# A change to a kernel

A Trainium2 kernel in raw Bass. Each change is traced through the code before it is run; then its result is given, and at the end why.

## The inputs

The reference program's inputs, by name, type and shape:

~~~text
L0_attn_x: float32 [16, 1024, 256]
L0_attn_Wq: float32 [128, 128]
L0_attn_Wk: float32 [128, 128]
L0_attn_Wv: float32 [128, 128]
L0_attn_Wo: float32 [256, 128]
L0_attn_bo: float32 [256]
L0_ffn_cn_w1: float32 [256, 256]
L0_ffn_cn_b1: float32 [256]
L0_ffn_cn_w2: float32 [256, 128]
L0_ffn_cn_b2: float32 [128]
L0_ffn_cn_w3: float32 [128, 64]
L0_ffn_cn_b3: float32 [64]
L0_ffn_cn_w4: float32 [64, 1]
L0_ffn_cn_b4: float32 [1]
L0_ffn_gc_w1: float32 [256, 128]
L0_ffn_gc_b1: float32 [128]
L0_ffn_gc_w2: float32 [128, 64]
L0_ffn_gc_b2: float32 [64]
L0_ffn_gc_w3: float32 [64, 1]
L0_ffn_gc_b3: float32 [1]
L0_ffn_adaptive_range: float32 [1]
~~~

## The kernel

This version passes the check below. Parts that the changes do not touch are left out, as marked.

~~~python
from contextlib import ExitStack
import concourse.bass as bass
from concourse import mybir
F32 = mybir.dt.float32
BF16 = mybir.dt.bfloat16
ACT = mybir.ActivationFunctionType
ALU = mybir.AluOpType
AX = mybir.AxisListType
P = 128
BANK = 512
EPS = 1e-5
TWO_ONES = 1.0 + 16256 * 2.0 ** -23
TERMS = [(0, 0), (0, 1), (0, 2), (1, 0), (1, 1), (2, 0)]
class Queue:
    def __init__(self):
        self.items, self.seen, self.last = [], {}, None
    def wait(self, *marks):
        for mark in marks:
            if mark is None:
                continue
            sem, value = mark
            if self.seen.get(id(sem), 0) < value:
                self.seen[id(sem)] = value
                self.items.append(lambda e, s=sem.sem, v=value: e.wait_ge(s, v))
    def do(self, emit, sem=None, by=1):
        if sem is None:
            self.items.append(emit)
            return None
        sem.value += by
        self.items.append(lambda e: emit(e).then_inc(sem.sem, by))
        self.last = (sem, sem.value)
        return self.last
# ... lines 33 to 35 left out
def attention_ffn_program(nc, a):
    N, S, E = a["x"].shape
    D = E // 2
    H = 16
    DH = D // H
    HP = H // 2
    NT = S // P
    NH = S // BANK
    TPH = BANK // P
    NG = H // 4
    ROWS = DH * len(TERMS)
    MROWS = 3
# ... lines 48 to 50 left out
    out_dram = a["out"].rearrange("n (p t) e -> n p t e", p=P)
    with ExitStack() as ctx:
        def sb(name, shape, dt=F32):
            return ctx.enter_context(nc.sbuf_tensor(name, shape, dt))
        def counter(name):
            return Counter(ctx.enter_context(nc.semaphore(name)))
        scoresT_ps = ctx.enter_context(nc.psum_tensor("scoresT_ps", [P, 4 * BANK], F32))
        max_ps = ctx.enter_context(nc.psum_tensor("max_ps", [P, 2 * BANK], F32))
        heads_ps = ctx.enter_context(nc.psum_tensor("heads_ps", [P, BANK], F32))
        misc_ps = ctx.enter_context(nc.psum_tensor("misc_ps", [P, BANK], F32))
        XS = 2
        x_in = sb("x_in", [P, NT, E])
        x_sb = sb("x_sb", [P, XS, NT, E])
        q_rows = sb("q_rows", [P, 2, HP, S], BF16)
        k_rows = sb("k_rows", [P, 2, HP, S], BF16)
        q_pad = sb("q_pad", [P, 2, 2, 2, BANK], BF16)
        q_pad_max = sb("q_pad_max", [P, 2, 2, BANK], BF16)
        v_sb = sb("v_sb", [P, 2, NT, H, DH + 2])
        NP = 2
        p_sb = sb("p_sb", [P, NP, 4, BANK])
        couple = sb("couple", [P, 4, BANK])
        headsT = sb("headsT", [P, NH, NG, BANK])
        parts = sb("parts", [P, 2, 3, S], BF16)
        tok = sb("tok", [P, NT, D])
        feat = sb("feat", [P, S])
        y_sb = sb("y_sb", [P, NT, E])
        y_flat = y_sb[:, :, :].rearrange("p t e -> p (t e)")
        proj_sb = [y_flat[:, 0:BANK], y_flat[:, BANK:2 * BANK]]
        rest_sb = [y_flat[:, 2 * BANK:3 * BANK], y_flat[:, 3 * BANK:4 * BANK]]
        state = sb("state", [P, 2, S])
        wq, wk, wv = sb("wq", [P, D]), sb("wk", [P, D]), sb("wv", [P, D])
        wo = sb("wo", [P, E])
        bo = sb("bo", [P, E])
        w1, w2, w3 = sb("w1", [P, 2, E]), sb("w2", [P, 2, D]), sb("w3", [P, D // 2])
        g1, g2 = sb("g1", [P, 2, D]), sb("g2", [P, D // 2])
        b1, b2, b3 = sb("b1", [P, 2]), sb("b2", [P, 1]), sb("b3", [D // 2, 1])
        gb1, gb2 = sb("gb1", [P, 1]), sb("gb2", [D // 2, 1])
        w4, g3 = sb("w4", [D // 2, 1]), sb("g3", [D // 2, 1])
        w4_all, g3_all = sb("w4_all", [D // 2, P]), sb("g3_all", [D // 2, P])
        b4, gb3, ar = sb("b4", [P, 1]), sb("gb3", [P, 1]), sb("ar", [P, 1])
        b4_half, gb3_half = sb("b4_half", [P, 1]), sb("gb3_half", [P, 1])
        ones = sb("ones", [D // 2, P])
        ident = sb("ident", [P, P])
        sign = sb("sign", [P, 1])
        tenth = sb("tenth", [P, 1])
        ar_token = sb("ar_token", [P, 1])
        ar_global = sb("ar_global", [P, 1])
        shift = sb("shift", [P, 1])
        MU = 2 * 2 * TPH
        max_parts = sb("max_parts", [P, 2, 2, MU])
        max_all = sb("max_all", [P, MU])
        max_rest = sb("max_rest", [P, MU])
        max_split = sb("max_split", [P, 2 * 2, MROWS, TPH], BF16)
        neg_rows = sb("neg_rows", [MROWS * MU, P], BF16)
        ident_bf = sb("ident_bf", [P, P], BF16)
        stats = sb("stats", [P, NT, 6])
        moments = sb("moments", [P, NT, 2])
        rstd = sb("rstd", [P, NT])
        offset = sb("offset", [P, NT])
        minus_half = sb("minus_half", [P, NT])
        recip = sb("recip", [P, H])
        sums = sb("sums", [P, 2, NH])
        mean_g = sb("mean_g", [P, 2])
        hg1, hg2, tg = sb("hg1", [P, 1]), sb("hg2", [D // 2, 1]), sb("tg", [P, 1])
        c_w = counter("weights_loaded")
# ... lines 116 to 122 stand in the diff
        c_st = counter("scoresT_done")
        c_pv = counter("pv_done")
        c_mm = counter("max_scores_done")
        c_mi = counter("misc_mm_done")
        c_ff = counter("ffn_mm_done")
        c_exp = counter("exp_done")
        c_act = counter("act_misc_done")
        c_red = counter("max_taken")
        c_dve = counter("dve_misc_done")
        c_pool = counter("pool_done")
        c_pad = counter("q_padded")
        pe, act, dve, pool, sp = Queue(), Queue(), Queue(), Queue(), Queue()
        def load(dst, src):
            return sp.do(lambda e: e.dma_start(dst, src), c_w, 16)
        def load_x_in(b, *free):
            sp.wait(*free)
            loaded_in[b] = sp.do(lambda e: e.dma_start(x_in[:, :, :], x_dram[b]), c_xin, 16)
        def load_x(b):
            slot = b % XS
            if b >= XS:
                sp.wait(stored[b - XS])
            loaded[b] = sp.do(lambda e: e.dma_start(x_sb[:, slot, :, :], x_dram[b]), c_x[slot], 16)
        loaded_in, loaded, stored = {}, {}, {}
# ... lines 146 to 155 left out
        load(g1[:, :, :], a["g1"].rearrange("(k p) n -> p k n", p=P))
        load(g2[:, :], a["g2"])
# ... lines 158 to 161 left out
        load(b3[:, :], a["b3"].rearrange("(p k) -> p k", k=1))
        load(gb1[:, :], a["gb1"].rearrange("(p k) -> p k", k=1))
        load(gb2[:, :], a["gb2"].rearrange("(p k) -> p k", k=1))
        load(b4[:, :], a["b4"].partition_broadcast(P))
        load(gb3[:, :], a["gb3"].partition_broadcast(P))
        weights = load(ar[:, :], a["ar"].partition_broadcast(P))
        m = pool.do(lambda e: e.memset(ident[:, :], 0.0), c_set_p)
        pool.wait(m)
        ident_set = pool.do(lambda e: e.affine_select(
            out=ident[:, :], in_=ident[:, :], compare_op=ALU.not_equal, fill=1.0, base=0,
            pattern=[[-1, P]], channel_multiplier=1), c_set_p)
        pool.wait(ident_set)
        pool.do(lambda e: e.tensor_copy(ident_bf[:, :], ident[:, :]), c_set_p)
        m = pool.do(lambda e: e.memset(minus_half[:, :], -0.5), c_set_p)
        m = pool.do(lambda e: e.memset(v_sb[:, :, :, :, DH:DH + 1], 1.0), c_set_p)
        ones_rows = lambda side: k_rows[64 * side + 32:64 * side + 64, :, :, :].rearrange(
            "p s h n -> p (s h n)").bitcast(F32)
        pool.wait(m)
        rows_set = pool.do(lambda e: e.memset(ones_rows(0), TWO_ONES), c_set_p)
# ... lines 181 to 196 stand in the diff
            dve.do(lambda e: e.tensor_scalar(gb3_half[:, :], gb3[:, :], 0.5, None, ALU.mult))
            dve.do(lambda e: e.tensor_scalar(tenth[:, :], sign[:, :], 0.1, None, ALU.mult))
            dve.do(lambda e: e.tensor_scalar(ar_token[:, :], sign[:, :], ar[:, 0:1], 0.3, ALU.mult, ALU.mult))
            derived = dve.do(lambda e: e.tensor_scalar(ar_global[:, :], sign[:, :], ar[:, 0:1], 0.7,
                                                       ALU.mult, ALU.mult), c_set)
            heads_free[0] = derived
# ... lines 203 to 210 stand in the diff
        v_ready, v_read = {}, {}
        main_end = {}
# ... lines 213 to 251 stand in the diff
            ready = yield from normalize(lambda t: tok[:, t, :], lambda t: x_in[:, t, 0:D], ready, st["tok"])
            if b + 1 < N:
# ... lines 254 to 278 stand in the diff
                    st["proj"][h] = m
                    yield from pause(3)
                    dve.wait(m)
                    m = dve.do(lambda e, mid=mid, rest=rest: e.tensor_copy(mid, rest), c_dve)
                    pool.wait(m)
                    st["rest"][h] = parts_ready = pool.do(
                        lambda e, mid=mid, lo=lo, rest=rest: e.tensor_tensor(lo, rest, mid, ALU.subtract), c_pool)
                    yield
            st["y"] = parts_ready
            return feat_ready, parts_ready
# ... lines 289 to 326 stand in the diff
                yield from pause(2)
# ... lines 328 to 362 stand in the diff
            ready = normalized[b]
# ... lines 364 to 407 stand in the diff
            for i, (h, g, side) in enumerate(sides):
                ready, u = ahead, (h * NG + g) % 2
                if i + 1 < len(sides):
                    ahead = pad(*sides[i + 1])
                if side == 0:
                    dve.wait(max_parts_read.get(u))
                n = 0
                for two in range(2):
                    for qb in range(TPH):
                        for kh in range(NH):
                            bank = max_ps[:, n % 2 * BANK:(n % 2 + 1) * BANK]
                            pe.wait(ready, reduced.get(n % 2))
                            pad_read[side] = m = pe.do(lambda e, bank=bank, s=side, t=two, q=qb, k=kh, p=2 * g + two:
                                                       e.matmul(bank, q_pad_max[:, s, t, q * P:(q + 1) * P],
                                                                k_rows[:, slot, p, k * BANK:(k + 1) * BANK],
                                                                start=True, stop=True), c_mm)
                            dve.wait(m)
                            col = (side * 2 + two) * TPH + qb
                            reduced[n % 2] = dve.do(lambda e, bank=bank, k=kh, c=col, u=u: e.tensor_reduce(
                                max_parts[:, u, k, c:c + 1], bank, AX.X, ALU.max), c_red)
                            n += 1
                            if side == 1 and n == 2 * TPH * NH:
                                stream["laying"] = lay_maxima(b, h, g, reduced[(n - 1) % 2])
                                next(stream["laying"])
                            yield
        stream = dict(batch=0, units=None, laying=None, count=0)
        def take_maxima(n):
            for _ in range(n):
# ... lines 436 to 438 left out
                if stream["units"] is None and b < N and b in rows_laid:
# ... lines 440 to 446 left out
        PER_GROUP = 2 * 2 * TPH * NH
        PER_BATCH = PER_GROUP * NH * NG
        SPLIT_TIME = 4
        reduced, pad_read, max_parts_read = {}, {}, {}
        def lay_maxima(b, h, g, ready):
            u = (h * NG + g) % 2
            dve.wait(ready, st["max_split"])
            max_parts_read[u] = m = dve.do(lambda e: e.tensor_tensor(
                max_all[:, :], max_parts[:, u, 0, :], max_parts[:, u, 1, :], ALU.max), c_dve)
            by_head = lambda tile: tile[:, :].rearrange("p (s q) -> p s q", q=TPH)
            hi, mid, lo = (max_split[:, :, j, :] for j in range(MROWS))
            pool.wait(m, st["max_split_read"])
            m = pool.do(lambda e: e.tensor_copy(hi, by_head(max_all)), c_pool)
            pool.wait(m)
            m = pool.do(lambda e: e.tensor_tensor(by_head(max_rest), by_head(max_all), hi, ALU.subtract), c_pool)
            pool.wait(m)
            m = pool.do(lambda e: e.tensor_copy(mid, by_head(max_rest)), c_pool)
            pool.wait(m)
            st["max_split"] = m = pool.do(lambda e: e.tensor_tensor(lo, by_head(max_rest), mid, ALU.subtract), c_pool)
# ... lines 466 to 476 stand in the diff
                for two in range(2):
                    at, n = 64 * side + ROWS, MROWS * TPH * (2 * side + two)
                    m = sp.do(lambda e, at=at, n=n, p=2 * g + two: e.dma_start(
                        q_rows[at:at + MROWS, b % 2, p, h * BANK:(h + 1) * BANK],
                        neg_rows[n:n + MROWS * TPH, :]), c_mrows, 16)
            st["neg_rows_read"] = mrows_laid[b, h, g] = m
        step_no = [0]
        LAY_TIME = 16
        PAD_AT = 4
        def needed(b, group):
            return min(b * PER_BATCH + (group + 1) * PER_GROUP + LAY_TIME, N * PER_BATCH)
        def pace(b, pieces):
            group, piece = divmod(pieces - 1 + 3 * (NT - PAD_AT), 3 * NT)
            return max(1, -(-(needed(b, group + 1) - stream["count"]) // (3 * NT - piece)))
        def pad_unit(b, h, g):
            u = (h * NG + g) % 2
            while stream["count"] < needed(b, h * NG + g) and stream["batch"] in rows_laid:
# ... lines 494 to 500 stand in the diff
                    q_pad[r, u, s, :, :], q_rows[r, b % 2, 2 * g:2 * g + 2, h * BANK:(h + 1) * BANK]), c_pad)
        padded = {}
        def attention_steps(b):
            slot = b % 2
            todo = [(h, g, kb) for h in range(NH) for g in range(NG) for kb in range(NT)]
            last = None
            def scores(n, h, g, kb, two):
                pair = 2 * g + two
                pe.wait(padded[b, h, g], exp_mark.get((n - 1, two)), ffn_banks[0])
                for side in range(2):
                    bank = scoresT_ps[:, (2 * two + side) * BANK:(2 * two + side + 1) * BANK]
                    f = lambda e, s=side, bank=bank: e.matmul(
                        bank, k_rows[:, slot, pair, kb * P:(kb + 1) * P], q_pad[:, (h * NG + g) % 2, s, two, :],
                        start=True, stop=True)
                    m = pe.do(f, c_st if side else None)
                unit_read[0, (h * NG + g) % 2] = m
                act.wait(m, pv_mark.get(n - NP), ffn_temps[0])
                exp_mark[n, two] = act.do(lambda e: e.activation(
                    p_sb[:, n % NP, 2 * two:2 * two + 2, :].rearrange("p h n -> p (h n)"),
                    scoresT_ps[:, 2 * two * BANK:(2 * two + 2) * BANK], ACT.Exp, scale=SCALE), c_exp)
            def weigh(n, h, g, kb):
                pe.wait(exp_mark[n, 0], exp_mark[n, 1], v_ready[b])
                if kb == 0:
                    pe.wait(heads_free[0])
                for j in range(4):
                    f = lambda e, j=j: e.matmul(
                        heads_ps[32 * j:32 * j + DH + 1, :], v_sb[:, slot, kb, 4 * g + j, 0:DH + 1],
                        p_sb[:, n % NP, j, :], start=(kb == 0), stop=(kb == NT - 1))
                    m = pe.do(f, c_pv if j == 3 else None)
                pv_mark[n] = m
                if kb == NT - 1:
                    act.wait(m, headsT_read.get((b - 1, h)))
                    heads_free[0] = heads_evac[b, h] = act.do(lambda e: e.activation(
                        headsT[:, h, g, :], heads_ps[:, :], ACT.Copy), c_act)
            units = [(b, h, g) for h in range(NH) for g in range(NG)] + [(b + 1, 0, 0)]
            if (b, 0, 0) not in padded:
                pad_unit(b, 0, 0)
            for h, g, kb in todo:
                if kb == PAD_AT:
                    nxt = units[h * NG + g + 1]
                    if nxt[0] in rows_laid:
# ... lines 542 to 550 left out
                last = (n, h, g, kb)
# ... lines 552 to 554 left out
        unit_read = {}
        heads_free, ffn_banks, ffn_temps = [None], [None], [None]
        def coupling(b):
# ... lines 558 to 562 left out
            bank = lambda c, i: scoresT_ps[:, (2 * c + i) * BANK:(2 * c + i + 1) * BANK]
# ... lines 564 to 569 left out
            cols = [slice(c * BANK, (c + 1) * BANK) for c in range(NH)]
            ready = {c: [state_ready[b]] for c in range(NH)}
# ... lines 572 to 575 left out
            def first(c, m):
                pe.wait(*ready[c])
# ... lines 578 to 582 left out
            def second(c):
# ... lines 584 to 589 left out
            def third(c):
                pe.wait(hidden[c])
                mk = matmul(bank(c, 1)[0:D // 2, :], w3[:, :], h2(c), 0, 1)
                hidden[c] = gelu(h3(c), bank(c, 1)[0:D // 2, :], b3[:, 0:1], mk)
                return
                yield
            def fourth(c):
                pe.wait(hidden[c])
                mk = matmul(bank(c, 0), w4_all[:, :], h3(c), 0, 1)
                act.wait(mk, *(last_tf.get(c) or ()))
                wrote = act.do(lambda e: e.activation(tf(c), bank(c, 0), ACT.Tanh, bias=b4_half[:, 0:1],
                                                      scale=0.5), c_act)
# ... lines 602 to 604 left out
                cs = act.do(lambda e: e.activation(tf(c), tf(c), ACT.Identity, bias=shift[:, 0:1],
                                                   scale=ar_token[:, 0:1]), c_act)
# ... lines 607 to 609 left out
            def twist(c):
                pool.wait(scaled[c], tw[0])
                t1 = pool.do(lambda e: e.tensor_tensor(twist_a, tf(c), state[:, 1, cols[c]], ALU.mult), c_pool)
                dve.wait(scaled[c], tw[1])
                t2 = dve.do(lambda e: e.tensor_tensor(twist_b, tf(c), state[:, 0, cols[c]], ALU.mult), c_dve)
                last_tf[c] = [t1, t2]
            def update(c):
                A, B = state[:, 0, cols[c]], state[:, 1, cols[c]]
                pool.wait(*last_tf[c])
                u1 = pool.do(lambda e: e.tensor_tensor(A, A, twist_a, ALU.add), c_pool)
                dve.wait(*last_tf[c])
                u2 = dve.do(lambda e: e.tensor_tensor(B, B, twist_b, ALU.subtract), c_dve)
                tw[:] = [u1, u2]
                ready[c] = [u1, u2]
            def matmul(out, lhs, rhs, k, of):
                return pe.do(lambda e: e.matmul(out, lhs, rhs, start=(k == 0), stop=(k == of - 1)),
                             c_ff if k == of - 1 else None)
            def gelu(dst, src, bias, mk):
                act.wait(mk)
                return act.do(lambda e: e.activation(dst, src, ACT.Gelu, bias=bias), c_act)
            for cycle in range(3):
                for layer, room, half, step in (
                        (first(0, 0), 1, 1, update), (first(0, 1), 1, 0, None), (first(1, 0), 1, 0, None),
                        (second(0), 1, 0, None), (first(1, 1), 2, 0, None), (third(0), 1, 0, None),
                        (second(1), 1, 0, None), (fourth(0), 2, 0, None), (third(1), 2, 0, twist),
                        (fourth(1), 2, 0, update), (nothing(), 2, 1, twist)):
                    for _ in layer:
                        yield 1
                    yield room
                    if step and half in scaled:
# ... lines 640 to 646 stand in the diff
            m = dve.do(lambda e: e.tensor_tensor(mean_g[:, :], sums[:, :, 0], sums[:, :, 1], ALU.add), c_dve)
            dve.wait(m)
            g_read[b] = m
# ... lines 650 to 670 stand in the diff
                                                               ALU.mult, ALU.add), c_pool)
            yield
        def valid(b):
            return 0 <= b < N
        def take(gen, n):
            for _ in range(n):
                if next(gen, "end") == "end":
                    return False
            return True
        def nothing():
            return
            yield
        for b in range(-2, N + 2):
            kept = {}
            if valid(b - 1) and (b - 1) not in loaded:
                load_x(b - 1)
            def background(b=b, kept=kept):
                if valid(b - 2) and b < N:
                    yield from pause(3)
                    yield from finish(b - 2, y_sb, [st["y"]])
                if valid(b - 1) and b < N:
                    yield from divide_heads(b - 1, 1)
                    yield from project_out(b - 1)
                    yield from pause(3)
                    yield from transpose_state(b - 1)
                if valid(b + 2):
                    kept["qk"] = yield from project_qk(b + 2)
            back = background()
            if valid(b):
                pieces, first_half = 0, 3 * (NG * NT + 2)
                for _ in attention_steps(b):
                    pieces += 1
                    take_maxima(pace(b, pieces))
                    if not take(back, 1) and pieces > first_half and (b, 0) not in divided:
                        back = divide_heads(b, 0)
                        take(back, 1)
                take(back, 1000)
# ... lines 708 to 715 stand in the diff
            if valid(b + 2):
                lay_rows(b + 2, kept["qk"][1], main_end.get(b))
                values = project_v(b + 2, kept["qk"][0], main_end.get(b))
# ... lines 719 to 735 stand in the diff
                    take(late, 2)
                    if n % 4 == 3:
                        take(values, 1)
            take(values, 1000)
            take(late, 1000)
        for b in range(max(0, N - XS), N):
            sp.wait(stored[b])
        block = ctx.enter_context(nc.Block())
        for register, queue in ((block.sync, sp), (block.tensor, pe), (block.scalar, act), (block.vector, dve),
                                (block.gpsimd, pool)):
            @register
            def _(e, queue=queue):
                for f in queue.items:
                    f(e)
def kernel(**inputs):
    import numpy as np
    import concourse.bacc as bacc
    from concourse.bass_utils import run_bass_kernel_spmd
    arr = {k: np.asarray(v) for k, v in inputs.items()}
    by_side = lambda w: np.ascontiguousarray(w.reshape(8, 2, 8, 128).transpose(3, 1, 2, 0).reshape(128, 128))
    given = {
# ... lines 757 to 762 left out
        "g1": arr["L0_ffn_gc_w1"], "gb1": arr["L0_ffn_gc_b1"], "g2": arr["L0_ffn_gc_w2"], "gb2": arr["L0_ffn_gc_b2"],
# ... lines 764 to 775 left out
~~~

## The check

Each version is built for the chip and then run in the instruction-level simulator with its race detector on. The run must end, and the outputs must be finite and agree with the reference within bounds. A version can fail by a data race, a semaphore race, a deadlock, NaN or inf, wrong values, a read of memory that it has not written, or a refusal by the build. The simulator fills memory that was never written with NaN and refuses most reads of bytes that still belong to an earlier tile. The race detector takes semaphore waits and drains, with what follows from them, as order. Queue order serves between TensorE's matmuls and transposes, except in the row-tile case below; on another engine it does not order a compute instruction's write after an earlier compute instruction's read, whatever the distance. It also counts as data races, when nothing orders them, two engines on one PSUM bank and 32-partition quadrant, reads included; two matmuls from different row tiles of one tiling mode into one bank and quadrant; and two Pool instructions in which different Q7 cores both read or both write the same 16 partitions, the cores being counted from each operand's start partition. A wait on an engine's compute instruction covers its earlier compute instructions. Most reads of SBUF or PSUM bytes last written under another tensor's name are refused, padding included.

## Change 1, to the kernel above

~~~diff
--- before.py
+++ after.py
@@ -116,7 +116,7 @@
         c_xin = counter("x_in_loaded")
         c_x = [counter(f"x_loaded{i}") for i in range(XS)]
         c_out = [counter(f"out_stored{i}") for i in range(XS)]
-        c_rows = [counter(f"rows_laid{i}") for i in range(2)]
+        c_rows = [[counter(f"rows_laid{i}_side{s}") for s in range(2)] for i in range(2)]
         c_mrows = counter("max_rows_laid")
         c_set = counter("constants_set")
         c_set_p = counter("constants_pool")
@@ -181,16 +181,16 @@
         pool.wait(rows_set)
         sp.wait(rows_set)
         pe.wait(ident_set, weights)
+        dve.do(lambda e: e.memset(sign[0:D // 2, :], 1.0))
+        dve.do(lambda e: e.memset(sign[D // 2:D, :], -1.0))
+        dve.do(lambda e: e.memset(q_pad[:, :, :, :, :], 0.0))
+        dve.do(lambda e: e.memset(q_pad_max[:, :, :, :], 0.0))
+        dve.do(lambda e: e.memset(heads_ps[:, :], 0.0))
+        ones_set = dve.do(lambda e: e.memset(ones[:, :], 1.0), c_set)
+        def set_rows():
+            sp.wait(dve.do(lambda e: e.memset(ones_rows(1), TWO_ONES), c_set))
         def derive_constants():
-            set_rows = dve.do(lambda e: e.memset(ones_rows(1), TWO_ONES), c_set)
-            sp.wait(set_rows)
-            dve.do(lambda e: e.memset(heads_ps[:, :], 0.0))
-            dve.do(lambda e: e.memset(sign[0:D // 2, :], 1.0))
-            dve.do(lambda e: e.memset(sign[D // 2:D, :], -1.0))
-            dve.do(lambda e: e.memset(q_pad[:, :, :, :, :], 0.0))
-            dve.do(lambda e: e.memset(q_pad_max[:, :, :, :], 0.0))
-            m = dve.do(lambda e: e.memset(ones[:, :], 1.0), c_set)
-            dve.wait(m, weights)
+            dve.wait(ones_set, weights)
             dve.do(lambda e: e.tensor_scalar(w4_all[:, :], ones[:, :], w4[:, 0:1], None, ALU.mult))
             dve.do(lambda e: e.tensor_scalar(g3_all[:, :], ones[:, :], g3[:, 0:1], None, ALU.mult))
             dve.do(lambda e: e.tensor_scalar(b4_half[:, :], b4[:, :], 0.5, None, ALU.mult))
@@ -203,8 +203,9 @@
             pe.wait(derived, rows_set)
             act.wait(derived)
             pool.wait(derived)
-        st = dict(misc=None, tok=None, feat=None, y=None, state=None, parts=[None, None], proj=[None, None], rest=[None, None],
-                  mom=(), recip=None, max_split=None, max_split_read=None, neg_rows_read=None)
+        st = dict(tok=None, feat=None, y=None, state=None, proj=[None, None], rest=[None, None],
+                  mom=[(), ()], recip=None, max_split=None, max_split_read=None, neg_rows_read=None)
+        st.update({bank: None for bank in range(4)})
         exp_mark, st_mark, pv_mark, heads_evac = {}, {}, {}, {}
         headsT_read = {}
         rows_laid, mrows_laid = {}, {}
@@ -213,39 +214,53 @@
         def pause(n):
             for _ in range(n):
                 yield
+        banks = [misc_ps[:, :], max_ps[:, 0:BANK], max_ps[:, BANK:2 * BANK], heads_ps[:, :]]
+        MISC, MAX, HEADS = 0, (1, 2), 3
+        rotation = [MISC, *MAX]
         def misc_job(emits):
-            pe.wait(st["misc"])
+            rotation.append(rotation.pop(0))
+            bank = rotation[-1]
+            pe.wait(st[bank])
             for f in emits[:-1]:
-                pe.do(f)
-            return pe.do(emits[-1], c_mi)
-        def row_stats(src, ready, buf_free=None):
-            dve.wait(ready, *st["mom"])
-            for t in range(NT):
+                pe.do(lambda e, f=f: f(e, banks[bank]))
+            return bank, pe.do(lambda e: emits[-1](e, banks[bank]), c_mi)
+        def row_stats(src, ready, blocks=range(NT)):
+            of = slice(blocks[0], blocks[-1] + 1)
+            dve.wait(ready)
+            for half in {t // TPH for t in blocks}:
+                dve.wait(*st["mom"][half])
+            for t in blocks:
                 m = dve.do(lambda e, t=t: e.bn_stats(stats[:, t, :], src(t)), c_dve)
                 yield
             dve.wait(m)
-            for t in range(NT):
+            for t in blocks:
                 m = dve.do(lambda e, t=t: e.bn_aggr(moments[:, t, :], stats[:, t, :]), c_dve)
             pool.wait(m)
-            m = pool.do(lambda e: e.tensor_scalar(rstd[:, :], moments[:, :, 1], EPS, None, ALU.add), c_pool)
+            m = pool.do(lambda e: e.tensor_scalar(rstd[:, of], moments[:, of, 1], EPS, None, ALU.add), c_pool)
             pool.wait(m)
-            m = pool.do(lambda e: e.tensor_tensor(rstd[:, :], rstd[:, :], minus_half[:, :], ALU.pow), c_pool)
-            m = pool.do(lambda e: e.tensor_scalar(offset[:, :], moments[:, :, 0], -1.0, None, ALU.mult), c_pool)
+            m = pool.do(lambda e: e.tensor_tensor(rstd[:, of], rstd[:, of], minus_half[:, of], ALU.pow), c_pool)
+            m = pool.do(lambda e: e.tensor_scalar(offset[:, of], moments[:, of, 0], -1.0, None, ALU.mult), c_pool)
             pool.wait(m)
-            return pool.do(lambda e: e.tensor_tensor(offset[:, :], offset[:, :], rstd[:, :], ALU.mult), c_pool)
-        def normalize(dst, src, ready, *free):
-            pool.wait(ready, *free)
+            return pool.do(lambda e: e.tensor_tensor(offset[:, of], offset[:, of], rstd[:, of], ALU.mult), c_pool)
+        def normalize(dst, src, ready, *free, blocks=range(NT), late=False):
+            helper, c_helper, every = (dve, c_dve, 2) if late else (pool, c_pool, 4)
+            helper.wait(ready, *free)
             act.wait(ready, *free)
-            for t in range(NT):
-                if t % 4 == 0:
-                    mp = pool.do(lambda e, t=t: e.tensor_scalar(dst(t), src(t), moments[:, t, 0:1], rstd[:, t:t + 1],
-                                                                ALU.subtract, ALU.mult), c_pool)
+            for t in blocks:
+                if t % every == 0:
+                    mp = helper.do(lambda e, t=t: e.tensor_scalar(dst(t), src(t), moments[:, t, 0:1], rstd[:, t:t + 1],
+                                                                  ALU.subtract, ALU.mult), c_helper)
                 else:
                     ma = act.do(lambda e, t=t: e.activation(dst(t), src(t), ACT.Identity, bias=offset[:, t:t + 1],
                                                             scale=rstd[:, t:t + 1]), c_act)
                     yield
-            st["mom"] = [mp, ma]
+            for half in {t // TPH for t in blocks}:
+                st["mom"][half] = [mp, ma]
             return [mp, ma]
+        def add_to(xb, y, ready, late):
+            adder, c_adder = (dve, c_dve) if late else (pool, c_pool)
+            adder.wait(*ready)
+            return adder.do(lambda e: e.tensor_tensor(xb, xb, y, ALU.add), c_adder)
         def project_qk(b):
             ready = yield from row_stats(lambda t: x_in[:, t, :], loaded_in[b])
             yield from pause(3)
@@ -254,25 +269,25 @@
                 load_x_in(b + 1, *ready)
             for h in range(NH):
                 pe.wait(*ready)
-                m = misc_job([lambda e, t=t: e.transpose(misc_ps[:, t % TPH * P:(t % TPH + 1) * P], tok[:, t, :],
+                bank, m = misc_job([lambda e, ps, t=t: e.transpose(ps[:, t % TPH * P:(t % TPH + 1) * P], tok[:, t, :],
                                                          ident[:, :]) for t in range(h * TPH, (h + 1) * TPH)])
                 st["tok"] = m
                 act.wait(m, st["feat"])
-                st["misc"] = feat_ready = act.do(lambda e, h=h: e.activation(
-                    feat[:, h * BANK:(h + 1) * BANK], misc_ps[:, :], ACT.Copy), c_act)
+                st[bank] = feat_ready = act.do(lambda e, ps=banks[bank], h=h: e.activation(
+                    feat[:, h * BANK:(h + 1) * BANK], ps[:, :], ACT.Copy), c_act)
                 yield from pause(2)
             for i, w in enumerate((wq, wk)):
                 for h in range(NH):
                     cols = slice(h * BANK, (h + 1) * BANK)
                     pe.wait(feat_ready)
-                    m = misc_job([lambda e, w=w, c=cols: e.matmul(misc_ps[:, :], w[:, :], feat[:, c],
+                    bank, m = misc_job([lambda e, ps, w=w, c=cols: e.matmul(ps[:, :], w[:, :], feat[:, c],
                                                                   start=True, stop=True)])
                     st["feat"] = m
                     hi, mid, lo = (parts[:, i, j, cols] for j in range(3))
                     proj, rest = proj_sb[h], rest_sb[h]
-                    act.wait(m, st["proj"][h], st["y"], st["parts"][i])
-                    got = act.do(lambda e, proj=proj: e.activation(proj, misc_ps[:, :], ACT.Copy), c_act)
-                    st["misc"] = got = act.do(lambda e, hi=hi: e.activation(hi, misc_ps[:, :], ACT.Copy), c_act)
+                    act.wait(m, st["proj"][h], st["y"], *rows_laid.get(b - 1, ()))
+                    got = act.do(lambda e, ps=banks[bank], proj=proj: e.activation(proj, ps[:, :], ACT.Copy), c_act)
+                    st[bank] = got = act.do(lambda e, ps=banks[bank], hi=hi: e.activation(hi, ps[:, :], ACT.Copy), c_act)
                     pool.wait(got, st["rest"][h])
                     m = pool.do(lambda e, hi=hi, proj=proj, rest=rest: e.tensor_tensor(rest, proj, hi, ALU.subtract),
                                 c_pool)
@@ -289,38 +304,37 @@
         def lay_rows(b, parts_ready, *free):
             slot = b % 2
             sp.wait(parts_ready, *free)
-            for i, rows in enumerate((q_rows, k_rows)):
-                for side in range(2):
+            for side in range(2):
+                for i, rows in enumerate((q_rows, k_rows)):
                     for n, term in enumerate(TERMS):
                         at = 64 * side + DH * n
                         m = sp.do(lambda e, i=i, s=side, at=at, part=term[i], rows=rows: e.dma_start(
-                            rows[at:at + DH, slot, :, :], parts[64 * s:64 * s + 64, i, part, :]), c_rows[slot], 16)
-            rows_laid[b] = m
-            st["parts"] = [m, m]
+                            rows[at:at + DH, slot, :, :], parts[64 * s:64 * s + 64, i, part, :]), c_rows[slot][side], 16)
+                rows_laid.setdefault(b, []).append(m)
         def project_v(b, feat_ready, *free):
             for h in range(NH):
                 pe.wait(feat_ready)
-                m = misc_job([lambda e, t=t: e.matmul(misc_ps[:, t % TPH * P:(t % TPH + 1) * P],
+                bank, m = misc_job([lambda e, ps, t=t: e.matmul(ps[:, t % TPH * P:(t % TPH + 1) * P],
                                                       feat[:, t * P:(t + 1) * P], wv[:, :], start=True, stop=True)
                               for t in range(h * TPH, (h + 1) * TPH)])
                 st["feat"] = m
                 act.wait(m, *free)
-                v_ready[b] = st["misc"] = act.do(lambda e, h=h: e.activation(
+                v_ready[b] = st[bank] = act.do(lambda e, ps=banks[bank], h=h: e.activation(
                     v_sb[:, b % 2, h * TPH:(h + 1) * TPH, :, 0:DH],
-                    misc_ps[:, :].rearrange("p (t h d) -> p t h d", t=TPH, h=H), ACT.Copy), c_act)
+                    ps[:, :].rearrange("p (t h d) -> p t h d", t=TPH, h=H), ACT.Copy), c_act)
                 yield
         def divide_heads(b, h):
             for t in range(h * TPH, (h + 1) * TPH):
                 cols = slice(t % TPH * P, (t % TPH + 1) * P)
                 pe.wait(heads_evac[b, h])
-                m = misc_job([lambda e, g=g, c=cols: e.transpose(misc_ps[:, g * P:(g + 1) * P], headsT[:, h, g, c],
+                bank, m = misc_job([lambda e, ps, g=g, c=cols: e.transpose(ps[:, g * P:(g + 1) * P], headsT[:, h, g, c],
                                                                  ident[:, :]) for g in range(NG)])
                 headsT_read[b, h] = m
-                by_head = misc_ps[:, :].rearrange("p (h c) -> p h c", h=H)
+                by_head = banks[bank][:, :].rearrange("p (h c) -> p h c", h=H)
                 dve.wait(m, st["recip"])
                 m = dve.do(lambda e, v=by_head: e.reciprocal(recip[:, :], v[:, :, DH]), c_dve)
                 dve.wait(m, st["tok"])
-                st["misc"] = st["recip"] = done = dve.do(lambda e, t=t, v=by_head: e.tensor_tensor(
+                st[bank] = st["recip"] = done = dve.do(lambda e, t=t, v=by_head: e.tensor_tensor(
                     tok[:, t, :].rearrange("p (h d) -> p h d", h=H), v[:, :, 0:DH],
                     recip[:, :].unsqueeze(2).to_broadcast([P, H, DH]), ALU.mult), c_dve)
                 divided[b, h] = done
@@ -328,35 +342,36 @@
         divided = {}
         def project_out(b):
             xb = x_sb[:, b % XS, :, :]
+            late = b == N - 1
             for h in range(NH):
                 pe.wait(divided[b, h])
-                m = misc_job([lambda e, t=t: e.transpose(misc_ps[:, t % TPH * P:(t % TPH + 1) * P], tok[:, t, :],
+                bank, m = misc_job([lambda e, ps, t=t: e.transpose(ps[:, t % TPH * P:(t % TPH + 1) * P], tok[:, t, :],
                                                          ident[:, :]) for t in range(h * TPH, (h + 1) * TPH)])
                 st["tok"] = m
                 act.wait(m, st["feat"])
-                st["misc"] = feat_ready = act.do(lambda e, h=h: e.activation(
-                    feat[:, h * BANK:(h + 1) * BANK], misc_ps[:, :], ACT.Copy), c_act)
+                st[bank] = feat_ready = act.do(lambda e, ps=banks[bank], h=h: e.activation(
+                    feat[:, h * BANK:(h + 1) * BANK], ps[:, :], ACT.Copy), c_act)
                 yield from pause(2)
             for t in range(0, NT, 2):
                 pe.wait(feat_ready)
-                m = misc_job([lambda e, t=t, u=u: e.matmul(misc_ps[:, u * E:(u + 1) * E],
+                bank, m = misc_job([lambda e, ps, t=t, u=u: e.matmul(ps[:, u * E:(u + 1) * E],
                                                            feat[:, (t + u) * P:(t + u + 1) * P], wo[:, :],
                                                            start=True, stop=True) for u in range(2)])
                 st["feat"] = m
                 dve.wait(m, st["y"])
-                st["misc"] = y_ready = dve.do(lambda e, t=t: e.tensor_tensor(
-                    y_sb[:, t:t + 2, :], misc_ps[:, :].rearrange("p (u e) -> p u e", u=2),
+                st[bank] = y_ready = dve.do(lambda e, ps=banks[bank], t=t: e.tensor_tensor(
+                    y_sb[:, t:t + 2, :], ps[:, :].rearrange("p (u e) -> p u e", u=2),
                     bo[:, :].unsqueeze(1).to_broadcast([P, 2, E]), ALU.add), c_dve)
                 yield from pause(2)
             ready = yield from row_stats(lambda t: y_sb[:, t, :], y_ready)
             yield from pause(3)
-            ready = yield from normalize(lambda t: y_sb[:, t, :], lambda t: y_sb[:, t, :], ready)
-            pool.wait(*ready, loaded[b])
-            ready = pool.do(lambda e: e.tensor_tensor(xb, xb, y_sb[:, :, :], ALU.add), c_pool)
+            ready = yield from normalize(lambda t: y_sb[:, t, :], lambda t: y_sb[:, t, :], ready,
+                                         late=late)
+            ready = add_to(xb, y_sb[:, :, :], [*ready, loaded[b]], late)
             yield from pause(8)
             ready = yield from row_stats(lambda t: xb[:, t, :], ready)
             yield from pause(3)
-            ready = yield from normalize(lambda t: y_sb[:, t, :], lambda t: xb[:, t, :], ready)
+            ready = yield from normalize(lambda t: y_sb[:, t, :], lambda t: xb[:, t, :], ready, late=late)
             normalized[b] = ready
         normalized = {}
         def transpose_state(b):
@@ -364,44 +379,46 @@
             for half in range(2):
                 for h in range(NH):
                     pe.wait(*ready)
-                    m = misc_job([lambda e, t=t, f=half: e.transpose(
-                        misc_ps[:, t % TPH * P:(t % TPH + 1) * P], y_sb[:, t, f * P:(f + 1) * P], ident[:, :])
+                    bank, m = misc_job([lambda e, ps, t=t, f=half: e.transpose(
+                        ps[:, t % TPH * P:(t % TPH + 1) * P], y_sb[:, t, f * P:(f + 1) * P], ident[:, :])
                         for t in range(h * TPH, (h + 1) * TPH)])
                     st["y"] = m
                     act.wait(m, st["state"], g_read.get(b - 1))
-                    st["misc"] = state_ready[b] = act.do(lambda e, f=half, h=h: e.activation(
-                        state[:, f, h * BANK:(h + 1) * BANK], misc_ps[:, :], ACT.Copy,
+                    st[bank] = state_ready[b] = act.do(lambda e, ps=banks[bank], f=half, h=h: e.activation(
+                        state[:, f, h * BANK:(h + 1) * BANK], ps[:, :], ACT.Copy,
                         accum_out=sums[:, f, h:h + 1]), c_act)
                     yield from pause(2)
         state_ready, g_read, updated = {}, {}, {}
-        def finish(b, y_sb, last_use):
-            slot = b % XS
-            xb = x_sb[:, slot, :, :]
-            for t in range(0, NT, 2):
-                pe.wait(*updated[b])
-                m = misc_job([lambda e, t=t, u=u, f=f: e.transpose(
-                    misc_ps[:, u * E + f * P:u * E + (f + 1) * P], state[:, f, (t + u) * P:(t + u + 1) * P], ident[:, :])
+        def finish(b, y_sb, last_use, blocks=range(NT)):
+            slot, late = b % XS, b >= N - 2
+            of = slice(blocks[0], blocks[-1] + 1)
+            for t in blocks[::2]:
+                pe.wait(*updated[b, t // TPH])
+                bank, m = misc_job([lambda e, ps, t=t, u=u, f=f: e.transpose(
+                    ps[:, u * E + f * P:u * E + (f + 1) * P], state[:, f, (t + u) * P:(t + u + 1) * P], ident[:, :])
                     for u in range(2) for f in range(2)])
                 st["state"] = m
                 act.wait(m, *last_use)
-                st["misc"] = y_ready = act.do(lambda e, t=t: e.activation(
-                    y_sb[:, t:t + 2, :], misc_ps[:, :].rearrange("p (u e) -> p u e", u=2), ACT.Copy), c_act)
+                st[bank] = y_ready = act.do(lambda e, ps=banks[bank], t=t: e.activation(
+                    y_sb[:, t:t + 2, :], ps[:, :].rearrange("p (u e) -> p u e", u=2), ACT.Copy), c_act)
                 yield from pause(2)
-            ready = yield from row_stats(lambda t: y_sb[:, t, :], y_ready)
+            ready = yield from row_stats(lambda t: y_sb[:, t, :], y_ready, blocks)
             yield from pause(3)
-            ready = yield from normalize(lambda t: y_sb[:, t, :], lambda t: y_sb[:, t, :], ready)
-            pool.wait(*ready)
-            st["y"] = ready = pool.do(lambda e: e.tensor_tensor(xb, xb, y_sb[:, :, :], ALU.add), c_pool)
+            ready = yield from normalize(lambda t: y_sb[:, t, :], lambda t: y_sb[:, t, :], ready, blocks=blocks,
+                                         late=late)
+            st["y"] = ready = add_to(x_sb[:, slot, of, :], y_sb[:, of, :], ready, late)
             sp.wait(ready)
-            stored[b] = sp.do(lambda e: e.dma_start(out_dram[b], xb), c_out[slot], 16)
+            stored[b] = sp.do(lambda e: e.dma_start(out_dram[b][:, of, :], x_sb[:, slot, of, :]), c_out[slot], 16)
             yield
         def maxima(b):
             slot = b % 2
-            dve.wait(rows_laid[b])
+            if b == 0:
+                rotation[:] = [MISC]
+                reduced.update({n: st[bank] for n, bank in enumerate(MAX)})
             sides = [(h, g, side) for h in range(NH) for g in range(NG) for side in range(2)]
             def pad(h, g, side):
                 rows = slice(64 * side, 64 * side + ROWS)
-                dve.wait(pad_read.get(side))
+                dve.wait(rows_laid[b][side], pad_read.get(side))
                 return dve.do(lambda e: e.tensor_copy(
                     q_pad_max[rows, side, :, :], q_rows[rows, slot, 2 * g:2 * g + 2, h * BANK:(h + 1) * BANK]), c_pad)
             ahead = pad(*sides[0])
@@ -466,11 +483,12 @@
             for _ in range(SPLIT_TIME):
                 yield
             pe.wait(m)
-            st["max_split_read"] = m = misc_job([lambda e: e.matmul(
-                misc_ps[0:MU * MROWS, 0:P], max_split[:, :, :, :].rearrange("p s j q -> p (s j q)"), ident_bf[:, :],
+            bank, m = misc_job([lambda e, ps: e.matmul(
+                ps[0:MU * MROWS, 0:P], max_split[:, :, :, :].rearrange("p s j q -> p (s j q)"), ident_bf[:, :],
                 start=True, stop=True)])
+            st["max_split_read"] = m
             act.wait(m, st["neg_rows_read"])
-            st["misc"] = m = act.do(lambda e: e.activation(neg_rows[:, :], misc_ps[0:MU * MROWS, 0:P], ACT.Copy,
+            st[bank] = m = act.do(lambda e, ps=banks[bank]: e.activation(neg_rows[:, :], ps[0:MU * MROWS, 0:P], ACT.Copy,
                                                            scale=-1.0), c_act)
             sp.wait(m, main_end.get(b - 2))
             for side in range(2):
@@ -494,7 +512,7 @@
                 take_maxima(1)
             while (b, h, g) not in mrows_laid:
                 take_maxima(1)
-            dve.wait(rows_laid[b], mrows_laid[b, h, g], unit_read.get((0, u)))
+            dve.wait(*rows_laid[b], mrows_laid[b, h, g], unit_read.get((0, u)))
             for side in range(2):
                 rows = slice(64 * side, 64 * side + ROWS + MROWS)
                 padded[b, h, g] = dve.do(lambda e, r=rows, s=side: e.tensor_copy(
@@ -640,7 +658,8 @@
                         step(half)
                     next(gl, None)
             update(1)
-            updated[b] = [*ready[0], *ready[1]]
+            for c in range(NH):
+                updated[b, c] = ready[c]
         last_tf, shift_ready = {}, {}
         def global_net(b):
             dve.wait(state_ready[b])
@@ -650,21 +669,21 @@
             m = dve.do(lambda e: e.tensor_scalar(mean_g[:, :], mean_g[:, :], 1.0 / S, None, ALU.mult), c_dve)
             yield
             pe.wait(m)
-            m = misc_job([lambda e, k=k: e.matmul(misc_ps[:, 0:1], g1[:, k, :], mean_g[:, k:k + 1], start=(k == 0),
+            bank, m = misc_job([lambda e, ps, k=k: e.matmul(ps[:, 0:1], g1[:, k, :], mean_g[:, k:k + 1], start=(k == 0),
                                                   stop=(k == 1)) for k in range(2)])
             act.wait(m)
-            st["misc"] = m = act.do(lambda e: e.activation(hg1[:, :], misc_ps[:, 0:1], ACT.Gelu, bias=gb1[:, 0:1]), c_act)
+            st[bank] = m = act.do(lambda e, ps=banks[bank]: e.activation(hg1[:, :], ps[:, 0:1], ACT.Gelu, bias=gb1[:, 0:1]), c_act)
             yield
             pe.wait(m)
-            m = misc_job([lambda e: e.matmul(misc_ps[0:D // 2, 0:1], g2[:, :], hg1[:, :], start=True, stop=True)])
+            bank, m = misc_job([lambda e, ps: e.matmul(ps[0:D // 2, 0:1], g2[:, :], hg1[:, :], start=True, stop=True)])
             act.wait(m)
-            st["misc"] = m = act.do(lambda e: e.activation(hg2[:, :], misc_ps[0:D // 2, 0:1], ACT.Gelu,
+            st[bank] = m = act.do(lambda e, ps=banks[bank]: e.activation(hg2[:, :], ps[0:D // 2, 0:1], ACT.Gelu,
                                                            bias=gb2[:, 0:1]), c_act)
             yield
             pe.wait(m)
-            m = misc_job([lambda e: e.matmul(misc_ps[:, 0:1], g3_all[:, :], hg2[:, :], start=True, stop=True)])
+            bank, m = misc_job([lambda e, ps: e.matmul(ps[:, 0:1], g3_all[:, :], hg2[:, :], start=True, stop=True)])
             act.wait(m)
-            st["misc"] = m = act.do(lambda e: e.activation(tg[:, :], misc_ps[:, 0:1], ACT.Tanh, bias=gb3_half[:, 0:1],
+            st[bank] = m = act.do(lambda e, ps=banks[bank]: e.activation(tg[:, :], ps[:, 0:1], ACT.Tanh, bias=gb3_half[:, 0:1],
                                                            scale=0.5), c_act)
             pool.wait(m)
             shift_ready[b] = pool.do(lambda e: e.tensor_scalar(shift[:, :], tg[:, :], ar_global[:, 0:1], tenth[:, 0:1],
@@ -708,8 +727,12 @@
                 if (b, 0) not in divided:
                     take(divide_heads(b, 0), 1000)
             elif b < 0:
-                while take(back, 1):
+                for n in range(1000):
+                    if not take(back, 1):
+                        break
                     take_maxima(1)
+                    if b == -2 and n == NT:
+                        set_rows()
                 if b == -2:
                     derive_constants()
             values = nothing()
@@ -719,17 +742,22 @@
             late = nothing()
             if b == N - 1:
                 load_x(N - 1)
+                st.update({MAX[0]: reduced[0], MAX[1]: reduced[1], HEADS: heads_free[0]})
+                rotation[:] = [MISC, *MAX, HEADS]
                 def late_out():
                     yield from divide_heads(N - 1, 1)
                     yield from project_out(N - 1)
                 late = late_out()
             elif b == N:
                 for last in range(max(0, N - 2), N - 1):
-                    late = finish(last, x_in, st["mom"])
+                    late = finish(last, x_in, [*st["mom"][0], *st["mom"][1]])
                     take(late, 2 * NT // 2)
                 take(transpose_state(N - 1), 1000)
             elif b == N + 1:
-                take(finish(N - 1, x_in, [st["y"]]), 1000)
+                first, second = (finish(N - 1, x_in, [st["y"]], range(h * TPH, (h + 1) * TPH)) for h in range(NH))
+                take(first, TPH)
+                while take(second, 1) | take(first, 1):
+                    pass
             if valid(b - 1):
                 for n, room in enumerate(coupling(b - 1)):
                     take_maxima(room)
~~~

### Trace

1. Hunks in order.
 - Counters: `c_rows` becomes one semaphore per slot and side.
 - Constants: the DVE memsets move ahead of `derive_constants`, and `ones_rows(1)` moves into `set_rows()`.
 - `st`: integer keys 0 to 3 for banks, and `mom` per half.
 - `misc_job` rotates over `misc_ps`, two `max_ps` banks and later `heads_ps`.
 - `row_stats`, `normalize`, `add_to`: block ranges and a DVE variant.
 - `project_qk`: `parts` is freed by `rows_laid.get(b - 1, ())`.
 - `lay_rows`: side is the outer loop, with a list of two marks.
 - `project_v`, `divide_heads`, `project_out`, `transpose_state`, `finish`: take `ps`; `finish` takes blocks.
 - `maxima`: `pad` waits on one side's rows.
 - `lay_maxima`, `pad_unit`, `coupling`, `global_net`: new marks.
 - Driver: `set_rows` at n == NT, the rotation for the tail, and `finish` in two halves.

2. Constants. On `c_set`, `ones_set` is 1, `set_rows` gives 2 and `derived` gives 3. Does a derived constant read `sign` or `ones` too early? `dve.wait(ones_set, weights)` covers the earlier memsets. Does a DMA into `k_rows[96:112]` race the memset of `ones_rows(1)`? At b = -2, `project_qk(0)` yields 8 times in `row_stats` and more after, so n == 8 is reached. `sp.wait` of value 2 is thus queued before `lay_rows(0)`, and PE's wait on `derived` (3) covers the memset. This is closed.

3. Rotation. The first job takes rotation [0,1,2] to [1,2,0] and uses bank 0; the next uses 1, then 2. Each caller sets `st[bank]` to the reader's mark with no yield after `misc_job`, and the next use waits `pe.wait(st[bank])`. Does the inner lambda pick up a later bank? `bank` is local to each call, so it does not.

4. Handover of the `max_ps` banks. When `maxima(0)` first runs, `rotation[:] = [MISC]` and `reduced` receives `st[1]` and `st[2]`. The first matmul into bank n % 2 has `pe.wait(ready, reduced.get(n % 2))`, so the ACT reads are ordered before it. At b == N - 1, `st` receives `reduced[0]`, `reduced[1]` and `heads_free[0]`. All maxima must be done by then: `needed` is capped at `N * PER_BATCH`, and the last `pad_unit` of the batch waits for that. This is closed.

5. `lay_rows`. With D = 128, H = 16, DH = 8 and ROWS = 48, side 0 fills partitions 0 to 47 and side 1 fills 64 to 111. SP issues 12 DMAs for side 0 on `c_rows[0][0]` (192 when complete), then 12 for side 1 on `c_rows[0][1]` (192). Each mark names its semaphore's full sum, so no partial sum is waited on. `project_qk(1)` waits for both marks of batch 0 before rewriting `parts`, so that reuse is ordered.

6. `pad` in `maxima(0)`. The old line was `dve.wait(rows_laid[b])`, covering the last of all 24 DMAs in its semaphore. The new one is `dve.wait(rows_laid[b][side], pad_read.get(side))`. The DVE copy for side 0 reads `q_rows[0:48]`, which is covered. What does PE then read? The matmul is `e.matmul(bank, q_pad_max[:, s, t, ...], k_rows[:, slot, p, ...])`. Both operands span 128 partitions, so a side 0 product also streams `k_rows[64:112]`, the bytes that the side 1 DMAs write.

7. Is that read ordered by another mark? In the first trip `ahead = pad(0, 0, 0)` gives `c_pad` = 1. The loop sets `ready = ahead` and only then queues `pad(0, 0, 1)`, which waits `c_rows[0][1]` and gives 2. PE waits for 1 only, plus `reduced[0]`, an ACT mark from a misc job. `pe.wait(derived, rows_set)` covers memsets only. `pad_unit` waits `*rows_laid[b]`, but that comes later.

8. Could PE have learned of side 1 through ACT? The wait on `rows_laid.get(0)` sits in the projection part of `project_qk(1)`. At b = -1 the driver takes one step of `back` and one maxima step alternately; the first steps of `back` are the `bn_stats` yields, and the first maxima matmul is queued among them, well before that ACT wait. `project_v(0)` at b = -2 waits for `feat_ready` and the free mark `main_end.get(-2)`, which is none. `load_x_in(1)` was issued before `lay_rows(0)` and its completion says nothing of later DMAs. The left-out lines of `take_maxima` are not printed; the printed condition only tests that the batch is in `rows_laid`.

9. Does SP's issue order help? No: the Trainium skill's DMA page says that DMAs on one queue are not completed in order and that only the full completion semaphore orders a dependent access. Here side 1's DMAs are even issued after those whose semaphore is awaited. So the first two side 0 matmuls of the first group read `k_rows[64:112]` with no order against 6 DMAs that write it. The zeros of `q_pad_max` in partitions 64 to 127 hide values only when the other factor is finite; partitions 64 to 95 of slot 0 were never set before these DMAs, so an early read would also meet NaN.

10. Middle trip: for the side 1 unit, `ready` is 2, which follows both sides, so units from there on are ordered for that batch. For batch 1 the same opening exists unless other marks have already carried side 1 to PE.

11. Tail. `finish(N - 1, ...)` in halves reads `updated[b, t // TPH]`, `mom` is held per half, and both stores add to `c_out[slot]` with the second mark naming the full sum. `x_in` is free after `st["y"]`, the add of the previous `finish`, since `late` ends before b = N + 1. In the DVE variant `helper.wait(ready)` orders the Pool statistics before their use. Nothing is found here.

12. Weighing. The unordered pair in steps 6 to 9 follows from the waits alone on every schedule: a PE read of `k_rows[64:112]` against side 1 DMA writes. NaN from the unset rows is a possible consequence, dependent on timing. The forecast is a data race on `k_rows`, reported first.

Verdict before the run: it fails with a data race (chance of passing: 6 in 100).

### Result

The version read memory that it had not written, or went out of bounds.

~~~text
RuntimeError: Attempt to read data for sbuf tensor k_rows (id: 9) accessed memory that's partially uninitialized
~~~

## Trying a fix

Steps 6, 7 and 9 found it. The message names only `k_rows` (id 9): the first side 0 matmul streams partitions 64 to 95 of slot 0 before side 1's DMAs write them. PE needs both marks; each `pad` can keep its own.

~~~diff
--- before.py
+++ after.py
@@ -423,4 +423,5 @@
                     q_pad_max[rows, side, :, :], q_rows[rows, slot, 2 * g:2 * g + 2, h * BANK:(h + 1) * BANK]), c_pad)
             ahead = pad(*sides[0])
+            pe.wait(*rows_laid[b])
             for i, (h, g, side) in enumerate(sides):
                 ready, u = ahead, (h * NG + g) % 2
~~~

Every maxima matmul now follows both full counts of `c_rows`, so no row of `k_rows` is read early. SP's DMAs are queued before `maxima(b)` starts, so no cycle of waits is visible. Later increments of a slot are ordered after the counted ones, because ACT waits for both marks before `parts` is rewritten. The remaining risk is a second fault in the bank rotation or the split tail, which the first error could have hidden; the printed marks there appear to hold. Chance of passing: 85 in 100.

The patched version passed the check.

The run confirms that waiting for both side marks suffices under the check; the patched version was not run on a chip. It cures the fault. The mark of `rows_laid[b][1]` also counts six q DMAs that side 0's matmuls do not read, so only the side 0 `pad` still runs ahead of side 1's rows. `lay_rows` is another place: k's side 1 rows could join the first mark. The bank rotation and split tail were not tested alone.

## Why change 1 failed

A matmul reads all partitions of both operands: a zero in `q_pad_max` does not stop the other operand being read, and both access patterns in the code span all 128 partitions. The Trainium skill's DMA page requires the completion semaphore before a dependent read. Before the change, `dve.wait(rows_laid[b])` waited for all 24 DMAs (384 on one counter), and `c_pad` carried that to PE.

On a chip (not run) finite leftover bytes times zero vanish, but a NaN or inf pattern could spoil the maximum.

The trace in hindsight. Steps 6 to 9 reached the cause; the ranking in step 12 went wrong. It made "a data race on `k_rows`" the first fault and "NaN from the unset rows" a mere consequence.

Step 9 had already stated that "partitions 64 to 95 of slot 0 were never set before these DMAs". It assumed such a read would surface as a race report or as NaN. The check refuses most reads of unwritten memory outright, this matmul's among them, so for batch 0 such an early read ends the run as soon as it executes.

The printed order made an early read likely: side 1's 12 DMAs are issued behind the 12 awaited, and beyond those the matmul waits only for a short DVE copy and for `reduced[0]`, likely an ACT mark of an earlier misc job. The missing wait also makes a race, but no run reported it.

To carry over. When one load semaphore is split by part, list for each consumer all the partitions its matmul streams, zero-padded ones included, and check that its waits, with what follows from them, cover every DMA into them. If some of those bytes have no earlier writer and the printed order makes an early read likely, forecast the unwritten read ahead of the race.
